# A change to a kernel

A Trainium2 kernel in raw Bass. Each change is traced through the code before it is run; then its result is given, and at the end why.

## The inputs

From the reference program:

~~~python
kernel_name = 'mk_macaron_d2_jaxref_r8_5c6e75'
~~~

The reference program's inputs, by name, type and shape:

~~~text
L0_attn_x: float32 [8, 512, 128]
L0_attn_A: float32 [32, 32]
L0_attn_Bm: float32 [32, 32]
L0_attn_C: float32 [128, 32]
L0_attn_D: float32 [128]
L0_attn_W_in: float32 [32, 128]
L0_attn_b_in: float32 [32]
L0_ffn_gate_w: float32 [8, 128]
L0_ffn_w1: float32 [8, 128, 512]
L0_ffn_b1: float32 [8, 512]
L0_ffn_w2: float32 [8, 512, 128]
L0_ffn_b2: float32 [8, 128]
L1_attn_w_qkv: float32 [128, 384]
L1_attn_w_out: float32 [128, 128]
L1_ffn_ln_gamma: float32 [128]
L1_ffn_ln_beta: float32 [128]
L1_ffn_mu: float32 [128, 16, 16]
L1_ffn_scale: float32 [1]
L1_ffn_w1: float32 [16, 128, 32]
L1_ffn_b1: float32 [16, 32]
L1_ffn_w2: float32 [16, 32, 128]
L1_ffn_b2: float32 [16, 128]
~~~

## The kernel

This version passes the check below. Parts that the changes do not touch are left out, as marked.

~~~python
from contextlib import ExitStack
import concourse.bass as bass
import numpy as np
from concourse import mybir
F32 = mybir.dt.float32
BF16 = mybir.dt.bfloat16
I32 = mybir.dt.int32
ALU = mybir.AluOpType
ACT = mybir.ActivationFunctionType
AX = mybir.AxisListType
P = 128
B, S, D = 8, 512, 128
T = B * S // P
TB = S // P
# ... lines 15 to 23 left out
H, DH = 16, 8
# ... lines 25 to 35 left out
R_COS, R_SIN, R_MQ, R_MK, R_ALL = 0, S, 2 * S, 2 * S + P, 2 * S + 2 * P
# ... lines 37 to 48 left out
def rotary_constants():
    c = np.zeros((P, R_ALL), np.float32)
    inv_freq = (1.0 / np.float32(10000.0) ** (np.arange(0, DH, 2, dtype=np.float32) / DH)).astype(np.float32)
    freqs = np.arange(S, dtype=np.float32)[None, :] * inv_freq[:, None]
    dim = (np.arange(P) // (H // 2)) % DH % (DH // 2)
    c[:, R_COS:R_COS + S] = np.cos(freqs)[dim]
    upper = (np.arange(P) // (H // 2)) % DH >= DH // 2
    c[:, R_SIN:R_SIN + S] = np.sin(freqs)[dim] * np.where(upper, 1, -1)[:, None]
# ... lines 57 to 62 left out
def peeled(engine, start, stop, body):
    body(start)
    with engine.Fori(start + 1, stop) as i:
        body(i)
class Chain:
    def __init__(self, engine, sem, n=0):
        self.engine, self.sem, self.n = engine, sem, n
# ... lines 70 to 77 left out
def build(nc, a, consts, rotary, out, xhat_dram, yrow_dram, stages="fsf"):
    ctx = ExitStack()
    with ctx:
# ... lines 81 to 97 left out
        xT = sb("xT", [P, 2, S])
        arena = sb("arena", [P, 2 * B * S])
# ... lines 100 to 182 left out
        cos, sin = rot[:, R_COS:R_COS + S], rot[:, R_SIN:R_SIN + S]
# ... lines 184 to 189 left out
        q_stack = [carve(arena, 4096 * i, (H, S), BF16) for i in range(2)]
        k_stack = [carve(arena2, 4096 * i, (H, S), BF16) for i in range(2)]
        prob_e = [carve(arena3, TB * E_LEN * i, (TB, E_LEN)) for i in range(2)]
        v_aug = [carve(arena4, 2048 * i, (TB, H, 32)) for i in range(2)]
        o_t = [carve(arena4, 4096 + 2048 * i, (TB, S)) for i in range(2)]
        raw = sb("raw", [P, 2, S])
        swapped = carve(arena2, 8192, (2, S))
        cut = sb("cut", [P, 2, 3, S], BF16)
        neg_m = sb("neg_m", [P, 2, TB, H])
        m_left = sb("m_left", [P, TB, DH])
        m_cut = sb("m_cut", [P, 2, TB, 3, H // 2], BF16)
        m_rows = carve(arena2, 10240, (2, S), BF16)[0:3 * H // 2]
        o_den = sb("o_den", [P, H])
        o_tok = carve(arena2, 9216, (TB, D))
        o_hd = arena2[:, 9728:9728 + S]
# ... lines 205 to 275 left out
        def setup_vector(dve, chain):
# ... lines 277 to 284 left out
            for w, n in ((0, 32), (1, 8)) if "f" in stages else ():
                v, left = bsplit[:, w, 0, 0:n], bsplit[:, w, 1, 0:n]
                part = [bparts[:, w, r, 0:n] for r in range(3)]
                chain(nc.vector.tensor_copy(part[0], v))
                chain(nc.vector.tensor_tensor(left, v, part[0], ALU.subtract))
                chain(nc.vector.tensor_copy(part[1], left))
                chain(nc.vector.tensor_tensor(part[2], left, part[1], ALU.subtract))
            dve.sem_inc(bias_cut, 1)
        def scan_setup_scalar(act):
# ... lines 294 to 302 left out
            act.sem_inc(placed_w, 1)
            for l in range(1, LEVELS):
# ... lines 305 to 307 left out
                act.sem_inc(pow_kept, 1)
# ... lines 309 to 328 left out
        def slots_unit_first(dve):
            dve.wait_ge(mixw_in, MIXW)
            nc.vector.tensor_tensor(mu_t[:, 0], mu[:], mu[:], ALU.mult).then_inc(mix_set[0], 1)
# ... lines 332 to 338 left out
        def slots_unit_last(dve, chain):
# ... lines 340 to 342 left out
            nc.vector.tensor_tensor(mu[:], mu[:], mu_t[:, 1], ALU.mult).then_inc(mix_set[3], 1)
# ... lines 344 to 350 left out
        def stats_take(dve, n, g):
            if n == len(stages) or ("take", n, g) in taken:
                return
            taken.add(("take", n, g))
# ... lines 355 to 364 left out
            nc.vector.tensor_tensor(st[:, 2, c], me, mo, ALU.add)
            nc.vector.tensor_tensor(st[:, 3, c], me, mo, ALU.subtract)
            stats_chain(nc.vector.tensor_tensor(st[:, 4, c], m2e, m2o, ALU.add))
            nc.vector.tensor_scalar(mean[:, c], st[:, 2, c], 0.5, None, ALU.mult)
            stats_chain(nc.vector.scalar_tensor_tensor(st[:, 5, c], st[:, 3, c], float(P // 4), st[:, 3, c], ALU.mult, ALU.mult))
            stats_chain(nc.vector.tensor_tensor(st[:, 6, c], st[:, 4, c], st[:, 5, c], ALU.add))
            scale, shift = ((1.0 + EPS) / P, EPS * EPS) if stages[n] == "m" else (1.0 / P, EPS)
            nc.vector.tensor_scalar(st[:, 7, c], st[:, 6, c], scale, shift, ALU.mult, ALU.add).then_inc(var_sem, 1)
        def stats_root(act, n, g):
            if n == len(stages) or ("root", n, g) in taken:
                return
            taken.add(("root", n, g))
# ... lines 377 to 379 left out
        def stats_finish(dve, n, g):
            if n == len(stages) or ("finish", n, g) in taken:
                return
            taken.add(("finish", n, g))
# ... lines 384 to 386 left out
            nc.vector.scalar_tensor_tensor(shift_by[:, c], mean[:, c], -1.0, rstd[:, c], ALU.mult, ALU.mult).then_inc(ready_sem, 1)
# ... lines 388 to 422 left out
        def ffn(n):
# ... lines 424 to 440 left out
            def vector(dve):
# ... lines 442 to 445 left out
                over_e = lambda v: v.unsqueeze(1).to_broadcast([P, E, T])
                over_t = lambda v: v.unsqueeze(2).to_broadcast([P, E, T])
                top, esum, prob, first, dest, lane, row = (r_t[:, k, :] for k in range(7))
                em = cst[:, C_EM:C_EM + E * T].rearrange("p (e t) -> p e t", e=E)
                chain(nc.vector.tensor_reduce(top, by_token(r_log[:]), AX.X, ALU.max))
                nc.vector.tensor_tensor(r_exp[:], r_log[:], over_e(top), ALU.subtract).then_inc(s["log_ready"], 1)
                chain(nc.vector.tensor_tensor(r_eq[:], r_log[:], over_e(top), ALU.is_equal))
                chain(nc.vector.tensor_tensor(r_scan[:], r_eq[:], em, ALU.mult))
# ... lines 454 to 457 left out
                chain(nc.vector.tensor_reduce(esum, by_token(r_log[:]), AX.X, ALU.add))
                chain(nc.vector.reciprocal(prob, esum))
                chain(nc.vector.tensor_scalar(prob, prob, 0.5, None, ALU.mult))
# ... lines 461 to 465 left out
                nc.vector.tensor_tensor_scan(flat(r_scan[:]), one, flat(r_tot[:]), 0.0, ALU.mult, ALU.add)
                chain(nc.vector.tensor_reduce(cnt, r_tot[:], AX.X, ALU.add))
                chain(nc.vector.tensor_scalar(r_ei[:, 0, :], cnt, float(P - 1), None, ALU.add))
                chain(nc.vector.tensor_scalar(r_ei[:, 1, :], r_ei[:, 0, :], 7, None, ALU.logical_shift_right))
                chain(nc.vector.tensor_copy(tiles, r_ei[:, 1, :]))
                nc.vector.tensor_tensor_scan(tiles_to, one[:, 0:E], tiles, 0.0, ALU.mult, ALU.add)
                chain(nc.vector.tensor_tensor_scan(cnt_to, one[:, 0:E], cnt, 0.0, ALU.mult, ALU.add))
                nc.vector.tensor_tensor(r_a, tiles_to, tiles, ALU.subtract)
                chain(nc.vector.tensor_tensor(r_b, cnt_to, cnt, ALU.subtract))
                chain(nc.vector.scalar_tensor_tensor(off, r_a, float(P), r_b, ALU.mult, ALU.subtract))
                chain(nc.vector.tensor_tensor(r_scan[:], r_scan[:], r_tot[:], ALU.subtract))
                chain(nc.vector.tensor_tensor(r_scan[:], r_scan[:], over_t(off), ALU.add))
                chain(nc.vector.tensor_tensor(flat(r_scan[:]), flat(r_scan[:]), bank[3][:, 0:256], ALU.add))
                chain(nc.vector.tensor_tensor(r_scan[:], r_scan[:], r_one[:], ALU.mult))
                chain(nc.vector.tensor_reduce(dest, by_token(r_scan[:]), AX.X, ALU.add))
# ... lines 481 to 489 left out
                ramp = cst[:, C_TILE:C_TILE + ROWS].unsqueeze(1).to_broadcast([P, T, ROWS])
                tcol = cst[:, C_TCOL:C_TCOL + T].unsqueeze(2).to_broadcast([P, T, ROWS])
                chain(nc.vector.tensor_tensor(tile_hot[:, 2], ramp, row.unsqueeze(2).to_broadcast([P, T, ROWS]), ALU.is_equal))
                nc.vector.tensor_tensor(tile_hot[:, 0], tile_hot[:, 2], tcol, ALU.mult)
                nc.vector.tensor_scalar(tile_hot[:, 1], tile_hot[:, 2], cst[:, C_P1:C_P1 + 1], None, ALU.mult).then_inc(s["hot_ready"], 1)
                ends = r_e[0:1, 2, :].unsqueeze(1).to_broadcast([1, ROWS, E])
                tile_no = cst[0:1, C_TILE:C_TILE + ROWS].unsqueeze(2).to_broadcast([1, ROWS, E])
                chain(nc.vector.tensor_tensor(expert_cmp[:], ends, tile_no, ALU.is_le))
                chain(nc.vector.tensor_reduce(expert_f[:], expert_cmp[:], AX.X, ALU.add))
# ... lines 499 to 502 left out
                chain(nc.vector.scalar_tensor_tensor(token, inv[:, 0:ROWS], float(P), inv[:, ROWS:], ALU.mult, ALU.add))
                chain(nc.vector.tensor_scalar(pad, token, 0.0, float(NOWHERE), ALU.is_equal, ALU.mult))
                nc.vector.tensor_scalar(gather_row[:], token, -1.0, 0.0, ALU.add, ALU.max)
                nc.vector.scalar_tensor_tensor(scatter_row[:], token, -1.0, pad, ALU.add, ALU.add).then_inc(s["rows_ready"], 1)
# ... lines 507 to 527 left out
                for g in range(GROUPS):
                    dve.wait_ge(back[g], at["back"][g] + 16)
                    for t in range(GT * g, GT * g + GT):
                        nc.vector.scalar_tensor_tensor(x[:, t, :], yback[:, t, :], prob[:, t:t + 1], x[:, t, :],
                                                       ALU.mult, ALU.add).then_inc(x_done[n + 1], 1)
# ... lines 533 to 647 left out
        def scan(n):
            s = {k: sem(f"s{n}_{k}") for k in (
                "v normed turned xT_ready u_mm u_kept ub_mm level_mm level_done d_added y_mm").split()}
            at = dict.fromkeys(s, 0)
            def vector(dve):
# ... lines 653 to 656 left out
                for l in range(LEVELS):
                    for g in range(2):
                        dve.wait_ge(s["level_mm"], 2 * l + g + 1)
                        dve.wait_ge(s["level_done"], 2 * l + g + 1)
                        nc.vector.tensor_tensor(half(state, g), half(state, g), bank[6 + g][:], ALU.add).then_inc(s["level_done"], 1)
                for b in range(B):
# ... lines 663 to 665 left out
                    nc.vector.tensor_tensor(tiles, tiles, bank[4 + b % 4][:], ALU.add).then_inc(x_done[n + 1], TB)
# ... lines 667 to 670 left out
            def gpsimd(pool):
                pool.wait_ge(scanw_in, 16 * (2 + 3 * NJ))
                with pool.Fori(0, B) as b:
                    pool.wait_ge(s["normed"], TB * b + TB)
                    tiles = x[:, bass.ds(TB * b, TB), :]
                    pool.tensor_tensor(tiles, tiles, d_rep[:].unsqueeze(1).to_broadcast([P, TB, D]), ALU.add).then_inc(s["d_added"], 1)
# ... lines 677 to 727 left out
        def mix(n):
            s, at = mix_sems, {k: v * stages[:n].count("m") for k, v in MIX_COUNTS.items()}
            def centre_vector(dve, g):
                dve.wait_ge(ready_sem, GROUPS * n + g + 1)
                for t in range(GT * g + BY_ACT, GT * g + GT):
                    nc.vector.tensor_scalar(xn[:, t, :], x[:, t, :], mean[:, t:t + 1], rstd[:, t:t + 1],
                                            ALU.subtract, ALU.mult).then_inc(s["centered_v"], 1)
            after_finish[n] = centre_vector
            def vector(dve):
# ... lines 737 to 740 left out
                for b in range(B):
                    dve.wait_ge(s["scaled"], at["scaled"] + b + 1)
                    tiles = xn[:, TB * b:TB * b + TB, :]
                    nc.vector.tensor_tensor(tiles, tiles, beta[:].unsqueeze(1).to_broadcast([P, TB, D]), ALU.add).then_inc(s["xn"], 1)
                norm, unit = st[:, 3, :], st[:, 4, :]
                for half in range(2):
# ... lines 747 to 750 left out
                    nc.vector.tensor_scalar(unit[:, c], unit[:, c], mscale[:, 0:1], None, ALU.mult).then_inc(s["unit_ready"], 1)
# ... lines 752 to 767 left out
                def keep_in(b):
                    dve.wait_ge(s["in_mm"], at["in_mm"] + b + 1)
                    dve.wait_ge(s["weights"], at["weights"] + b + 1)
                    for j in range(2):
                        nc.vector.tensor_scalar(slot_in[:, j, :], bank[1][:, j * D:j * D + D], inv_d[:, bass.ds(b, 1), j:j + 1], None,
                                                ALU.mult).then_inc(s["in_kept"], 1)
# ... lines 774 to 789 left out
                chain(nc.vector.tensor_scalar(inv_c[:], inv_c[:], 0.5, None, ALU.mult))
                chains["m"] = chain.n
                for h in range(2):
                    for j in range(2):
                        dve.wait_ge(s["out_mm"], at["out_mm"] + 2 * h + j + 1)
                        nc.vector.tensor_tensor(slot_out[:, h, 4 * j:4 * j + 4, :], bank[2 + 2 * h + j][:].rearrange("p (b d) -> p b d", b=4),
                                                mb2[:, h, :].unsqueeze(1).to_broadcast([P, 4, D]), ALU.add).then_inc(s["out_kept"], 1)
                for b in range(B):
                    dve.wait_ge(s["y_mm"], at["y_mm"] + b + 1)
                    for k in range(TB):
                        t = TB * b + k
                        nc.vector.scalar_tensor_tensor(x[:, t, :], bank[Y_BANK[b % 4]][:, k * D:k * D + D], inv_c[:, t:t + 1], x[:, t, :],
                                                       ALU.mult, ALU.add).then_inc(x_done[n + 1], 1)
# ... lines 803 to 805 left out
            def gpsimd(pool):
                pool.wait_ge(mixw_in, MIXW)
                for b in range(B):
# ... lines 809 to 814 left out
                    pool.tensor_tensor(tiles, tiles, gamma[:].unsqueeze(1).to_broadcast([P, TB, D]), ALU.mult).then_inc(s["scaled"], 1)
                def units(b):
# ... lines 817 to 821 left out
                    pool.tensor_tensor(xh[:, TB * h:TB * h + TB, :], xn[:, tiles, :], st[:, 4, tiles].unsqueeze(2).to_broadcast([P, TB, D]),
                                       ALU.mult).then_inc(s["unit"], 1)
# ... lines 824 to 935 left out
                    for m in range(2):
                        pe.wait_ge(s[f"kept_c{m}"], at[f"kept_c{m}"] + b + 1)
                        for k in range(2):
                            for j in range(2):
                                c = SLOTS * k + P * j
                                last = pe.transpose(bank[6 + m][:, c:c + P], disp_s[:, h, j, (2 * m + k) * P:(2 * m + k + 1) * P], ident)
                        last.then_inc(s[f"turn_d{m}"], 1)
                def slots_in(b, h):
                    for m in range(2):
                        pe.wait_ge(s[f"kept_d{m}"], at[f"kept_d{m}"] + b + 1)
                    for j in range(2):
                        for k in range(TB):
                            last = pe.matmul(bank[1][:, j * D:j * D + D], disp[:, h, k, j * P:j * P + P], xn[:, bass.ds(TB * b + k, 1), :],
                                             start=(k == 0), stop=(k == TB - 1))
                    last.then_inc(s["in_mm"], 1)
                def turn_slots(b):
                    pe.wait_ge(s["in_kept"], at["in_kept"] + 2 * b + 2)
                    if later(b):
                        pe.wait_ge(s["slotT"], at["slotT"] + b)
                    for j in range(2):
                        last = pe.transpose(bank[1][:, SLOTS + j * P:SLOTS + j * P + P], slot_in[:, j, :], ident)
                    last.then_inc(s["in_turned"], 1)
                def step(b, h):
                    turn_tokens(b + 1, 1 - h)
                    if later(b):
                        turn_slots(b - 1)
                    turn_c(b, h)
                    logits_c(b + 1, 1 - h)
                    turn_d(b, h)
                    logits_d(b + 1, 1 - h)
                    slots_in(b, h)
                turn_tokens(0, 0)
                logits_c(0, 0)
                logits_d(0, 0)
                step(0, 0)
                step(1, 1)
                step(2, 0)
                with pe.Fori(1, 3) as i:
                    step(2 * i + 1, 1)
                    step(2 * i + 2, 0)
                turn_slots(6)
                turn_c(7, 1)
                turn_d(7, 1)
                slots_in(7, 1)
                turn_slots(7)
                pe.wait_ge(s["slotT"], at["slotT"] + B)
                pe.wait_ge(mixw_in, MIXW)
                for g in range(MG):
                    if g >= 2:
                        pe.wait_ge(s["h_gelu"], at["h_gelu"] + MG * (g - 1))
                    for q in range(MG):
                        last = pe.matmul(bank[g % 2][MH * q:MH * q + MH, 0:P], mw1[:, MG * g + q, :],
                                         slotT[:, MG * g + q].rearrange("p b s -> p (b s)"), start=True, stop=True)
                    last.then_inc(s["h_mm"], 1)
                for h in range(2):
                    pe.wait_ge(s["h_gelu"], at["h_gelu"] + MG * (2 * h + 2))
                    for j in range(2):
                        for b in range(4 * j, 4 * j + 4):
                            for g in (2 * h, 2 * h + 1):
                                r = 64 * (g % 2)
                                last = pe.matmul(bank[2 + 2 * h + j][r:r + 64, (b % 4) * D:(b % 4) * D + D],
                                                 hid_diag[:, g, b].rearrange("p q s -> p (q s)"), mw2[:, g, :], start=True, stop=True)
                        last.then_inc(s["out_mm"], 1)
                pe.wait_ge(s["out_kept"], at["out_kept"] + 4)
                for b in range(B):
                    if b >= 4:
                        pe.wait_ge(x_done[n + 1], TB * (b - 3))
                    for k in range(TB):
                        for j in range(2):
                            last = pe.matmul(bank[Y_BANK[b % 4]][:, k * D:k * D + D], combT[:, j, b, k * P:k * P + P], slot_out[:, j, b, :],
                                             start=(j == 0), stop=(j == 1))
                    last.then_inc(s["y_mm"], 1)
            return dict(sync=lambda sp: None, vector=vector, scalar=scalar, tensor=tensor, gpsimd=gpsimd)
# ... lines 1009 to 1021 stand in the diff
            def active(i, step):
                if not isinstance(i, int):
                    return True
                lo, hi = RANGE[step if step in RANGE else step[0]]
                return lo <= i <= hi
            before = {}
            count = 0
            for i in range(-1, B + 2):
                before[i] = count
                count += sum(active(i, step) for _, step in STEPS)
            def uses_before(i):
                return before[i] if isinstance(i, int) else before[2] + len(STEPS) * (i - 2)
            def odd_jobs(i, hh):
                base = uses_before(i)
                for k, (slot, step) in enumerate(st for st in STEPS if active(i, st[1])):
                    if slot == hh:
                        yield step, base + k
            def maxing(i):
                return not isinstance(i, int) or 0 <= i < B
            def exping(i):
                return not isinstance(i, int) or 1 <= i <= B
            SUM_BLOCKS = {1: (0,), 2: (1,), 3: (2, 3)}
            def groups(i, hh):
                if hh % 4:
                    g = hh // 4 - 1
                    b = i - 1
                    if g < 0:
                        g, b = 3, i - 2
                    if not isinstance(i, int) or 0 <= b < B:
                        yield b, g, 4 * b + g
            MAX_UNITS = ((0, (3,)), (1, (2, 0)), (2, (1,)))
            UNITS = {}
            for hh in range(H):
                UNITS[hh] = [("a", hh, hh + hh // 2)]
                if hh % 2:
                    UNITS[hh].append(("b", hh, hh + hh // 2 + 1))
            N_UNITS = H + H // 2
            def turns(engine, body):
                for i in (-1, 0, 1):
                    body(i, i % 2)
                with engine.Fori(1, 3) as r:
                    for par in range(2):
                        body(2 * r + par, par)
                for i in range(6, B + 2):
                    body(i, i % 2)
            def tensor(pe):
                pe.wait_ge(att_w, 1)
                def step_(i, par, step, m):
                    nxt = 1 - par
                    to = bank[7]
                    if m is not None and not (isinstance(m, int) and m == 0):
                        pe.wait_ge(s["misc_read"], m)
                    if step == "xt":
                        for k in range(TB):
                            pe.wait_ge(s["normed"], TB * (i + 1) + k + 1)
                            last = pe.transpose(to[:, k * P:k * P + P], xh[:, 4 * nxt + k, :], ident)
                    elif step[0] == "p":
                        last = pe.matmul(to[:], wqk[:, int(step[1]), :], xT[:, nxt, :], start=True, stop=True)
                    elif step == "v":
                        for k in range(TB):
                            last = pe.matmul(to[:, k * P:k * P + P], xT[:, par, k * P:k * P + P], wqkv[:, 2 * D:], start=True, stop=True)
                    elif step[0] == "m":
                        half = int(step[1])
                        pe.wait_ge(s["m_cut"], 2 * i + 1 if half == 0 else 2 * i)
                        for k in range(TB):
                            last = pe.transpose(to[0:3 * HALF, :].bitcast(BF16)[:, k * P:k * P + P],
                                                m_cut[:, half, k].rearrange("p c h -> p (c h)"), ident_bf[:])
                    elif step[0] == "n":
                        pe.wait_ge(s["sums_read"], TB * (i - 1))
                        k = int(step[1])
                        for g in range(TB):
                            last = pe.transpose(to[:, g * P:g * P + P], o_t[par][:, g, k * P:k * P + P], ident)
                    elif step == "to":
                        for k in range(TB):
                            last = pe.transpose(to[:, k * P:k * P + P], o_tok[:, k, :], ident)
                    elif step == "wo":
                        for k in range(TB):
                            last = pe.matmul(to[:, k * P:k * P + P], o_hd[:, k * P:k * P + P], wout[:], start=True, stop=True)
                    last.then_inc(s["misc_mm"], 1)
                def maxima(i, par, hh, unit, blocks):
                    half = hh // HALF
                    if hh % HALF == 0 and unit == 0:
                        pe.wait_ge(stack_in[half], 16 * 2 * len(Q_PART) * (i + 1))
                    number = 3 * (H * i + hh) + unit
                    to = bank[number % 2 if isinstance(i, int) else (3 * hh + unit) % 2]
                    if not (isinstance(i, int) and number < 2):
                        pe.wait_ge(s["max_read"], number - 1)
                    for col, k in zip((0, 3 * P), blocks):
                        n_keys = (k + 1) * P
                        pe.matmul(to[:, col:col + n_keys], q_stack[par][0:STACK, hh, k * P:k * P + P], k_stack[par][0:STACK, hh, 0:n_keys],
                                  start=True, stop=False)
                        last = pe.matmul(to[:, col + k * P:col + n_keys], ident_bf[:], mask_q[:], start=False, stop=True)
                    last.then_inc(s["max_mm"], 1)
                def exponents(i, par, hh, which):
                    prev = 1 - par
                    rows = STACK + 3
                    if hh % HALF == 0:
                        pe.wait_ge(m_in[hh // HALF], 16 * i)
                    for kind, h, u in UNITS[hh][which:which + 1]:
                        number = N_UNITS * (i - 1) + u
                        b0 = 2 + 2 * (u % 2)
                        if not (isinstance(i, int) and number < 2):
                            pe.wait_ge(s["prob"], number - 1)
                        for head, k, to in (((h, 0, bank[b0][:]), (h, 1, bank[b0 + 1][:, 0:3 * P]), (h, 3, bank[b0 + 1][:, 3 * P:])) if kind == "a"
                                            else ((h - 1, 2, bank[b0][:, 0:2 * P]), (h, 2, bank[b0][:, 2 * P:]))):
                            pe.matmul(to, k_stack[prev][0:rows, head, k * P:k * P + P], q_stack[prev][0:rows, head, k * P:], start=True, stop=False)
                            last = pe.matmul(to[:, 0:P], ident_bf[:], mask_k[:], start=False, stop=True)
                        last.then_inc(s["exp_mm"], 1)
                def sums(b, g, number, vpar, blocks):
                    if blocks[0] == 0:
                        pe.wait_ge(s["prob"], N_UNITS * b + 6 * g + 6)
                        pe.wait_ge(s["values"], b + 1)
                        if later(number):
                            pe.wait_ge(s["sums_read"], number)
                    for k in blocks:
                        for j in range(4):
                            last = pe.matmul(bank[6][32 * j:32 * j + 32, k * P:], v_aug[vpar][:, k, 4 * g + j, :],
                                             prob_e[g % 2][:, j, E_AT[k]:E_AT[k] + S - k * P], start=(k == 0), stop=(k == TB - 1))
                    if blocks[-1] == TB - 1:
                        last.then_inc(s["sums_mm"], 1)
                def body(i, par):
                    for hh in range(H):
                        for turn, (unit, blocks) in enumerate(MAX_UNITS):
                            if maxing(i):
# ... lines 1146 to 1152 stand in the diff
                                for step, m in odd_jobs(i, hh):
                                    step_(i, par, step, m)
                turns(pe, body)
            def vector(dve):
                chain = Chain(dve, s["v"])
                if n == stages.index("a"):
                    dve.wait_ge(attw_in, 48)
                    nc.vector.tensor_copy(ident_bf[:], ident)
                    nc.vector.tensor_copy(mask_q[:], rot[:, R_MQ:R_MQ + P])
                    nc.vector.tensor_copy(mask_k[:], rot[:, R_MK:R_MK + P])
                    for m in range(2):
                        w = wqkv[:, m * D:m * D + D].rearrange("p (a h d) -> p a d h", a=2, d=DH)
                        for half in range(2):
                            last = nc.vector.tensor_copy(wqk[:, m, :].rearrange("p (a d h) -> p a d h", a=2, d=DH)[:, half], w[:, half])
# ... lines 1167 to 1172 stand in the diff
                                frm = bank[number % 2 if isinstance(i, int) else (3 * hh + unit) % 2]
                                dve.wait_ge(s["max_mm"], number + 1)
                                for col, k in zip((0, 3 * P), blocks):
                                    last = nc.vector.tensor_reduce(neg_m[:, par, k, hh:hh + 1], frm[:, col:col + (k + 1) * P], AX.X, ALU.max, negate=True)
                                last.then_inc(s["max_read"], 1)
                            if hh % HALF == HALF - 1:
                                half = hh // HALF
                                dve.wait_ge(s["max_read"], 3 * (H * i + hh) + 3)
                                v = neg_m[:, par, :, HALF * half:HALF * half + HALF]
                                c = [m_cut[:, half, :, r, :] for r in range(3)]
                                for op in ((c[0], v), (m_left[:], v, c[0]), (c[1], m_left[:]), (c[2], m_left[:], c[1])):
                                    if len(op) == 2:
                                        ins = nc.vector.tensor_copy(*op)
                                    else:
                                        ins = nc.vector.tensor_tensor(*op, ALU.subtract)
                                    last = ins.then_inc(s["den"], 1)
                                    den_count[0] += 1
                                    dve.wait_ge(s["den"], den_at(i))
                                dve.sem_inc(s["m_cut"], 1)
                        for step, m in odd_jobs(i, hh):
                            if step[0] == "m":
                                half = int(step[1])
                                dve.wait_ge(s["misc_mm"], m + 1)
                                prior = (i - 1 if half else i)
                                if not (isinstance(prior, int) and prior < 1):
                                    dve.wait_ge(m_in[half], 16 * prior)
                                nc.vector.tensor_copy(m_rows[:, half, :], bank[7][0:3 * HALF, :].bitcast(BF16)[:, 0:S]).then_inc(s["m_rows"], 1)
                                dve.wait_ge(s["m_rows"], rows_count(i, half))
                                dve.sem_inc(s["misc_read"], 1)
                            elif step[0] == "n":
                                k = int(step[1])
                                dve.wait_ge(s["misc_mm"], m + 1)
                                got = bank[7][:].rearrange("p (h c) -> p h c", c=32)
                                nc.vector.reciprocal(o_den[:], got[:, :, DH]).then_inc(s["den"], 1)
                                den_count[0] += 1
                                dve.wait_ge(s["den"], den_at(i))
                                nc.vector.tensor_tensor(o_tok[:, k, :].rearrange("p (h c) -> p h c", c=DH), got[:, :, 0:DH],
                                                        o_den[:].unsqueeze(2).to_broadcast([P, H, DH]), ALU.mult).then_inc(s["misc_read"], 1)
                            elif step == "wo":
                                dve.wait_ge(s["misc_mm"], m + 1)
                                tiles = x[:, bass.ds(TB * (i - 2), TB), :]
                                nc.vector.tensor_tensor(tiles, tiles, bank[7][:].rearrange("p (k d) -> p k d", k=TB), ALU.add).then_inc(x_done[n + 1], TB)
                                dve.wait_ge(x_done[n + 1], TB * (i - 1))
                                dve.sem_inc(s["misc_read"], 1)
                den_count = [0]
                den_base = {}
                def den_at(i):
                    if isinstance(i, int):
                        return den_count[0]
                    return den_count[0] + 24 * (i // 2 - 1) if False else den_loop(i)
                def den_loop(i):
                    return loop_den[0] + den_count[0] - loop_den[1]
                def rows_count(i, half):
# ... lines 1226 to 1233 stand in the diff
                        loop_den[0] = den_count[0] + 24 * (r - 1)
                        for par in range(2):
                            body(2 * r + par, par)
                        assert den_count[0] - loop_den[1] == 24
                    den_count[0] += 24
                    for i in range(6, B + 2):
                        if i == B + 1:
                            for g in range(GROUPS - 1):
                                stats_after(dve, n + 1, g)
                        body(i, i % 2)
                    stats_after(dve, n + 1, GROUPS - 1)
                turns_v()
            def scalar(act):
                for g in range(GROUPS):
                    stats_root(act, n, g)
                act.wait_ge(ready_sem, GROUPS * n + GROUPS)
                def body(i, par):
                    if i == B + 1 if isinstance(i, int) else False:
                        for g in range(GROUPS - 1):
                            stats_root(act, n + 1, g)
                    nxt = 1 - par
                    for hh in range(H):
                        if hh == 0 and active(i, "xt"):
                            if not (isinstance(i, int) and i < 1):
                                act.wait_ge(s["misc_mm"], uses_before(i) - 1)
                            for k in range(TB):
                                t = bass.ds(TB * (i + 1) + k, 1)
                                nc.scalar.activation(xh[:, 4 * nxt + k, :], x[:, t, :], ACT.Identity, bias=shift_by[:, t],
                                                     scale=rstd[:, t]).then_inc(s["normed"], 1)
                        if exping(i):
                            for kind, h, u in UNITS[hh]:
                                number = N_UNITS * (i - 1) + u
                                b0 = 2 + 2 * (u % 2)
                                g = hh // 4
                                if hh % 4 == 0 and kind == "a" and not (isinstance(i, int) and 4 * (i - 1) + g - 1 < 1):
                                    act.wait_ge(s["sums_mm"], 4 * (i - 1) + g - 1)
                                act.wait_ge(s["exp_mm"], number + 1)
                                if kind == "a":
                                    frm = psum_pair[u % 2]
                                    to = prob_e[g % 2][:, h % 4, 0:2 * S]
                                else:
                                    frm = bank[b0][:].rearrange("p (h c) -> p h c", h=2)
                                    to = prob_e[g % 2][:, h % 4 - 1:h % 4 + 1, E_AT[2]:E_AT[2] + 2 * P]
                                nc.scalar.activation(to, frm, ACT.Exp, scale=DH ** -0.5).then_inc(s["prob"], 1)
                        for b, g, number in groups(i, hh):
                            if hh % 4 != 3:
                                continue
                            vpar = par if g == 3 else 1 - par
                            act.wait_ge(s["sums_mm"], number + 1)
                            nc.scalar.copy(o_t[vpar][:, g, :], bank[6][:]).then_inc(s["sums_read"], 1)
                        for step, m in odd_jobs(i, hh):
                            if step == "xt":
                                act.wait_ge(s["misc_mm"], m + 1)
                                nc.scalar.copy(xT[:, nxt, :], bank[7][:]).then_inc(s["misc_read"], 1)
                            elif step[0] == "p":
                                r = int(step[1])
                                act.wait_ge(s["misc_mm"], m + 1)
                                if later(i + 1):
                                    act.wait_ge(s["rope_read"], i + 1)
                                nc.scalar.copy(raw[:, r, :], bank[7][:]).then_inc(s["misc_read"], 1)
                            elif step == "v":
                                act.wait_ge(s["misc_mm"], m + 1)
                                act.wait_ge(s["set_up"], 6)
                                nc.scalar.copy(v_aug[par][:, :, :, 0:DH], bank[7][:].rearrange("p (k h d) -> p k h d", k=TB, h=H)).then_inc(s["values"], 1)
                                act.wait_ge(s["values"], i + 1)
                                act.sem_inc(s["misc_read"], 1)
                            elif step == "to":
                                act.wait_ge(s["misc_mm"], m + 1)
                                nc.scalar.copy(o_hd[:], bank[7][:]).then_inc(s["misc_read"], 1)
                turns(act, body)
            def gpsimd(pool):
                if n and stages[n - 1] == "m":
                    pool.wait_ge(mix_sems["h_mm"], MG * stages[:n].count("m"))
                elif n:
                    pool.wait_ge(x_done[n], T)
                pool.wait_ge(zeroed, 2)
                setup = Chain(pool, s["set_up"])
                for i in range(2):
                    setup(pool.memset(k_stack[i][32:64].rearrange("p h t -> p (h t)").bitcast(F32), ONE_ONE))
                for i in range(2):
                    setup(pool.memset(v_aug[i][:], 0.0))
                    setup(pool.memset(v_aug[i][:, :, :, DH:DH + 1], 1.0))
                for b in (1, 2):
                    rotate(pool, pool, b)
                with pool.Fori(3, 7) as b:
                    rotate(pool, pool, b)
                rotate(pool, pool, 7)
            def rotate(pool, issue, b):
                off = [k for k, st in enumerate(x for x in STEPS if active(b - 1, x[1])) if st[1] == "p1"][0]
# ... lines 1323 to 1346 stand in the diff
                pool.sem_inc(s["rope_read"], 1)
                pool.sem_inc(s["parts"], 1)
            def sync(sp):
                sp.wait_ge(s["set_up"], 2)
                def maximum(b, par, half):
                    sp.wait_ge(s["m_rows"], 2 * b + 1 + half)
                    sp.dma_start(q_stack[par][STACK:STACK + 3, HALF * half:HALF * half + HALF, :], m_rows[:, half, :]).then_inc(m_in[half], 16)
                def swap(i):
                    off = [k for k, st in enumerate(x for x in STEPS if active(i, x[1])) if st[1] == "p1"][0]
                    sp.wait_ge(s["misc_read"], uses_before(i) + off + 1)
                    for r in range(4):
                        to = 32 * (r ^ 1)
                        sp.dma_start(swapped[to:to + 32], raw[32 * r:32 * r + 32]).then_inc(swap_in, 16)
                def stack(b, par, half):
                    if half == 0:
                        sp.wait_ge(s["parts"], b + 1)
                    if not (isinstance(b, int) and b < 2):
                        sp.wait_ge(s["exp_mm"], N_UNITS * (b - 2) + N_UNITS // 2 * (half + 1))
                    for r in range(len(Q_PART)):
                        for m, to, part in ((0, q_stack, Q_PART), (1, k_stack, K_PART)):
                            sp.dma_start(to[par][DH * r:DH * r + DH, HALF * half:HALF * half + HALF, :],
                                         cut[64 * half:64 * half + 64, m, part[r], :]).then_inc(stack_in[half], 16)
                def body(i, par):
                    if not isinstance(i, int) or 1 <= i <= B:
                        maximum(i - 1, 1 - par, 1)
                    if active(i, "xt"):
                        swap(i)
                    if maxing(i):
                        maximum(i, par, 0)
                    if active(i, "xt"):
                        for half in range(2):
                            stack(i + 1, 1 - par, half)
                turns(sp, body)
            return dict(sync=sync, vector=vector, scalar=scalar, tensor=tensor, gpsimd=gpsimd)
        kinds = {"f": ffn, "s": scan, "m": mix, "a": attention}
        parts = [kinds[k](n) for n, k in enumerate(stages)]
        block = ctx.enter_context(nc.Block())
        @block.sync
        def _(sp):
            load_sync(sp)
            for part in parts:
                part["sync"](sp)
            to = out.rearrange("b (k p) d -> p (b k) d", p=P)
            for g in range(GROUPS):
                sp.wait_ge(x_done[len(stages)], GT * g + GT)
                sp.dma_start(to[:, GT * g:GT * g + GT, :], x[:, GT * g:GT * g + GT, :]).then_inc(stored_out, 16)
            sp.wait_ge(stored_out, 16 * GROUPS)
        @block.scalar
        def _(act):
            load_scalar(act)
            for part in parts:
                part["scalar"](act)
        @block.vector
        def _(dve):
            for g in range(GROUPS):
                stats_after(dve, 0, g)
            setup_vector(dve, Chain(dve, sem("setup_v")))
            if early:
                slots_unit_first(dve)
            for part in parts:
                part["vector"](dve)
        @block.gpsimd
        def _(pool):
            setup_gpsimd(pool)
            for part in parts:
                part["gpsimd"](pool)
        @block.tensor
        def _(pe):
            setup_tensor(pe)
            for part in parts:
                part["tensor"](pe)
STAGES = "fsfmam"
def kernel(**inputs):
    import concourse.bacc as bacc
# ... lines 1421 to 1426 left out
    out = nc.dram_tensor("out", (B, S, D), F32, kind="ExternalOutput").ap()
    xhat_dram = nc.dram_tensor("xhat_rows", (B * S, D), F32).ap()
    yrow_dram = nc.dram_tensor("result_rows", (B * S, D), F32).ap()
    build(nc, {k[3:]: v for k, v in ap.items()}, ap["in_consts"], ap["in_rotary"], out, xhat_dram, yrow_dram, STAGES)
    return run_bass_kernel_spmd(nc, [arrays], core_ids=[0]).results[0]["out"]
~~~

## The check

Each version is built for the chip and then run in the instruction-level simulator with its race detector on. The run must end, and the outputs must be finite and agree with the reference within bounds. A version can fail by a data race, a semaphore race, a deadlock, NaN or inf, wrong values, a read of memory that it has not written, or a refusal by the build. The simulator fills memory that was never written with NaN and refuses most reads of bytes that still belong to an earlier tile.

## Change 1, to the kernel above

~~~diff
--- before.py
+++ after.py
@@ -1009,13 +1009,13 @@
         def attention(n):
             s = {k: sem(f"a{n}_{k}") for k in (
                 "v normed misc_mm misc_read rope_v parts max_mm max_read exp_mm "
-                "prob values sums_mm sums_read m_cut m_rows den set_up rope_read tick".split())}
+                "prob values sums_mm sums_read m_cut m_rows den set_up rope_read sines".split())}
             stack_in = [sem(f"a{n}_stack_in{i}") for i in range(2)]
             m_in = [sem(f"a{n}_m_in{i}") for i in range(2)]
             swap_in = sem(f"a{n}_swap_in")
             at = dict.fromkeys(s, 0)
             HALF = H // 2
-            STEPS = ((0, "xt"), (1, "m1"), (2, "p0"), (3, "p1"), (7, "n0"), (8, "n1"), (9, "m0"),
+            STEPS = ((0, "xt"), (1, "p0"), (2, "p1"), (3, "m1"), (7, "n0"), (8, "n1"), (9, "m0"),
                      (10, "n2"), (11, "n3"), (12, "to"), (13, "wo"), (15, "v"))
             RANGE = {"x": (-1, B - 2), "p": (-1, B - 2), "m1": (1, B), "m0": (0, B - 1), "n": (2, B + 1), "t": (2, B + 1),
                      "w": (2, B + 1), "v": (0, B - 1)}
@@ -1146,7 +1146,7 @@
                                 maxima(i, par, hh, unit, blocks)
                             if exping(i) and turn < len(UNITS[hh]):
                                 exponents(i, par, hh, turn)
-                            if turn == 1:
+                            if turn == 0:
                                 for b, g, number in groups(i, hh):
                                     sums(b, g, number, par if g == 3 else 1 - par, SUM_BLOCKS[hh % 4])
                             if turn == (1 if hh % 2 == 0 else 2):
@@ -1167,6 +1167,9 @@
                     last.then_inc(att_w, 1)
                 def body(i, par):
                     for hh in range(H):
+                        if hh == 6 and active(i, "xt"):
+                            dve.wait_ge(swap_in, 16 * 4 * (i + 2))
+                            nc.vector.tensor_tensor(swapped[:], swapped[:], sin.unsqueeze(1).to_broadcast([P, 2, S]), ALU.mult).then_inc(s["sines"], 1)
                         if maxing(i):
                             for unit, blocks in MAX_UNITS:
                                 number = 3 * (H * i + hh) + unit
@@ -1226,8 +1229,9 @@
                     return 2 * i if half else 2 * i + 1
                 loop_den = [0, 0]
                 def turns_v():
+                    body(-1, 1)
                     rotate(dve, nc.vector, 0)
-                    for i in (-1, 0, 1):
+                    for i in (0, 1):
                         body(i, i % 2)
                     with dve.Fori(1, 3) as r:
                         loop_den[1] = den_count[0]
@@ -1323,24 +1327,23 @@
                 pool.wait_ge(s["misc_read"], uses_before(b - 1) + off + 1)
                 pool.wait_ge(swap_in, 16 * 4 * (b + 1))
                 for m in range(2):
+                    issue.tensor_tensor(raw[:, m, :], raw[:, m, :], cos, ALU.mult).then_inc(s["rope_v"], 1)
+                pool.wait_ge(s["sines"], b + 1)
+                for m in range(2):
                     part = [cut[:, m, r, :] for r in range(3)]
-                    done = 14 * b + 7 * m + 2
+                    done = 12 * b + 5 * m + 2
                     v, w = raw[:, m, :], swapped[:, m, :]
-                    issue.tensor_tensor(v, v, cos, ALU.mult).then_inc(s["rope_v"], 1)
-                    issue.tensor_tensor(w, w, sin, ALU.mult).then_inc(s["rope_v"], 1)
                     pool.wait_ge(s["rope_v"], done)
-                    issue.tensor_tensor(v, v, w, ALU.add).then_inc(s["rope_v"], 1)
-                    pool.wait_ge(s["rope_v"], done + 1)
                     if m == 0 and later(b):
                         for half in range(2):
                             pool.wait_ge(stack_in[half], 16 * 2 * len(Q_PART) * b)
-                    pool.sem_inc(s["tick"], 1)
-                    issue.tensor_copy(part[0], v).then_inc(s["rope_v"], 1)
+                    issue.tensor_tensor(part[0], v, w, ALU.add).then_inc(s["rope_v"], 1)
+                    pool.wait_ge(s["rope_v"], done + 1)
+                    issue.tensor_tensor(v, v, w, ALU.add).then_inc(s["rope_v"], 1)
                     pool.wait_ge(s["rope_v"], done + 2)
+                    issue.tensor_tensor(part[1], v, part[0], ALU.subtract).then_inc(s["rope_v"], 1)
+                    pool.wait_ge(s["rope_v"], done + 3)
                     issue.tensor_tensor(v, v, part[0], ALU.subtract).then_inc(s["rope_v"], 1)
-                    pool.wait_ge(s["rope_v"], done + 3)
-                    pool.sem_inc(s["tick"], 1)
-                    issue.tensor_copy(part[1], v).then_inc(s["rope_v"], 1)
                     pool.wait_ge(s["rope_v"], done + 4)
                     issue.tensor_tensor(part[2], v, part[1], ALU.subtract).then_inc(s["rope_v"], 1)
                     pool.wait_ge(s["rope_v"], done + 5)
~~~

### Trace

1. Hunks in order.
 - Semaphore `tick` becomes `sines`.
 - `STEPS`: p0 and p1 move to slots 1 and 2, and m1 moves to slot 3 (bank 7, `misc_mm`, `misc_read`, `m_rows`).
 - PE `sums` moves from turn 1 to turn 0 (bank 6, `prob_e`, `v_aug`).
 - DVE `body` gains, at hh 6, `swapped *= sin` behind `swap_in`, incrementing `sines`.
 - `turns_v` runs `body(-1, 1)` before `rotate(dve, nc.vector, 0)`.
 - `rotate` drops the sine multiply and the two copies, waits on `sines`, and counts 12 per block on `rope_v`.

2. Names. The printed lines that used `tick` were its two `sem_inc` lines, both removed, and no printed line waited on it. So no wait is lost with it. `sines` has one incrementer (DVE) and one wait, `pool.wait_ge(s["sines"], b + 1)`.

3. `rope_v` arithmetic. Block 0: two cos multiplies give 2. For m=0, `done = 2`; the ops part0, v+w, part1, v-part0, part2 bring 3, 4, 5, 6, 7, awaited as done+1 to done+5. For m=1, `done = 5 + 2 = 7`, ending at 12. Block 1 starts at 12: cos gives 14, and `done = 12 + 2 = 14`. Block 7 ends at 96. Every wait needs all increments issued so far, so none can be met by a different one.

4. `rope_v` is incremented by DVE for block 0 and by Pool afterwards. Can Pool's cos for block 1 add early? Pool first waits for `misc_read` of p1 in body 0. ACT copies p0 there only after `act.wait_ge(s["rope_read"], i + 1)` = 1, and that increment follows DVE's last `rope_v` wait. The two are ordered.

5. Hazards inside `rotate`. part0 = bf16(v+w) reads v and w; then v is overwritten behind done+1. part1 = v - part0 reads v; v is overwritten behind done+3. part2 reads v and part1 behind done+4. The arithmetic is the old split with the rounding folded into the outputs of the add (part0) and the subtract (part1), so the values agree. The Trainium skill warns that Pool instructions are not a barrier between Q7 cores; a semaphore wait stands between each dependent pair.
 The two cos multiplies touch different `raw[:, m, :]`, and both are awaited by `done` at m=0. The first write of `cut` still follows the `stack_in` waits, which stand before part0.

6. New operand. `swapped` is [P, 2, S] and sin [P, S] is broadcast to [P, 2, S]: fp32, SBUF, both from partition 0, so the two-quadrant hang rule does not apply. The DVE wait on `attw_in` precedes the reads of `rot`, as the mask copies from `rot` right after it show. `swapped` lies at arena2 words 8192 to 9215; `o_tok` starts at 9216, so the write stays inside.

7. Is `swapped` complete at the DVE multiply? Body -1 waits for 64: four DMAs of 16, the full count. Body 0 waits for 128, body 3 for 320, body 6 for 512. Could a later swap fill the count early? The next swap waits on p1's `misc_read`, which needs ACT's `rope_read` wait, which needs the previous `rotate`, which waited for the previous full count. The same chain orders the overwriting DMA after both the DVE multiply and Pool's last read of w. Pool's in-place cos on `raw` comes after `swap_in`, so the swap DMA has finished reading.

8. Does DVE at hh 6 deadlock? First trip: body -1 has only xt, p0, p1 active. DVE's `att_w` increment precedes `turns_v`, so PE can run; ACT reads p0 without a rope wait because i+1 = 0. SP issues swap(-1), DVE multiplies, and `rotate(…, 0)` follows with `sines` at 1. In the old order `rotate` came first and `sines` would never have come; the moved `body(-1, 1)` closes that.
 Body 0: PE maxima need `stack_in` for block 0, supplied through `parts` 1 after that `rotate`; DVE reaches body 0 only then. p0 and p1 run at PE hh 1 and 2, the swap follows, and DVE passes hh 6.

9. Middle trip, i=3. SP's order is `maximum(2, …, 1)`, then `swap(3)`, so the swap needs `m_rows` ≥ 6, which is m1 of body 3. m1 sits at hh 3: PE needs `m_cut` ≥ 6 (set at hh 15 of body 2) and p1's read by ACT at hh 2. DVE handles m1 at hh 3, before its hh 6 wait, and waits for `m_in[1]` ≥ 32, the DMA for block 1 issued in body 2. ACT's p0 wait `rope_read` ≥ 4 needs `rotate(3)`, whose `sines` ≥ 4 came from DVE body 2, hh 6.
 SP must first clear stack(3, half 1) of body 2, which needs `exp_mm` ≥ 48, the end of PE body 2 and before DVE's wait here. So the graph only points backwards.

10. Is m1 at hh 3 late for its consumer? `exponents` at hh 8 waits `m_in[1]` ≥ 16·i, and SP sends that DMA before swap(i). PE has issued m1 by hh 3. While DVE waits at hh 6, PE may stall on `max_read`, but nothing the swap needs is behind that stall.

11. Step numbering. `odd_jobs`, `swap` and `rotate` all enumerate `STEPS` through `active`, so p1's offset becomes 2 everywhere, symbolic bodies 2 to 5 included, where all twelve steps are active. PE's `misc_read` ≥ m before p0 now means xt has been copied to `xT`. Bank 7 stays strictly handed over: each writer waits for the preceding reader. `rows_count` still sees m1 (2i) before m0 (2i+1).

12. `sums` at turn 0. At hh = 4g+5 the wait is `prob` ≥ 24b+6g+6, units of heads up to 4g+3, whose exponents PE issued one or more heads earlier. `sums_read` ≥ number needs ACT's copy at hh 4g+3 of the preceding group, whose sums end at PE hh 4g+3, turn 0. ACT produces its own exponents of that head before waiting on `sums_mm`, and PE's turn-0 sums do not need that head's second unit. For g=3, at hh 1 to 3 of the next body, the needed units are all from the body before, and `values` ≥ b+1 from two bodies earlier. `prob_e[g % 2]` reuse remains under ACT's `sums_mm` wait.

13. Last trips. Body 6 does the swap and multiply for block 7 (`sines` = 8), and `rotate(pool, pool, 7)` waits for 8. Bodies 7 to 9 lack xt, so the new wait is skipped. The `den` count is untouched, as the new op does not increment it, so the assertion of 24 per loop trip still holds.

14. Forecast. The riskiest new access is the DVE in-place write of `swapped`, between SP's DMA and Pool's read; `dve.wait_ge(swap_in, 16 * 4 * (i + 2))` and `pool.wait_ge(s["sines"], b + 1)` close it, and `rope_read` closes the reuse. The riskiest ordering, hh 6 against the later m1, resolves because m1 is at hh 3. No fault was met, so the version is expected to pass; the residue is the builder's unseen treatment of the removed `tick` increments.

Verdict before the run: it passes the check (chance of passing: 88 in 100).

### Result

The version passed the check.

## Why change 1 passed

A near version failed with a data race:

~~~text
RaceCondition: Single-core race (core 0)
WRITE(raw) without proper synchronization with prior op READ(raw) that updates a4_swap_in to 80, but this WRITE only waited on a4_swap_in >= 64. The prior op is SDMA packets on HWDGE queue of SP (qSPDynamicHW) engines 0,1,2,3,4,5,6,7,8,9,10,11,12,13,14,15 (#97 on engine 0).
Prior Instruction I-197 :  SP DMACopy wait:S[a4_misc_read]>=6 out=[dt.float32@arena2_set+352256:[[10752, 32], [1, 1024]]] in=[dt.float32@raw_set:[[1024, 32], [1, 1024]]] queue=qSPDynamicHW mode=Copy oob_is_err=True cce_op=AluOpType.bypass single_packet=False ant_dge_precooked=False  update:S[a4_swap_in]+=16
[cut]
~~~

From that version to this one:

~~~diff
--- before.py
+++ after.py
@@ -1326,4 +1326,5 @@
                 off = [k for k, st in enumerate(x for x in STEPS if active(b - 1, x[1])) if st[1] == "p1"][0]
                 pool.wait_ge(s["misc_read"], uses_before(b - 1) + off + 1)
+                pool.wait_ge(swap_in, 16 * 4 * (b + 1))
                 for m in range(2):
                     issue.tensor_tensor(raw[:, m, :], raw[:, m, :], cos, ALU.mult).then_inc(s["rope_v"], 1)
~~~

The place most easily broken is `raw`. SP's `swap` reads it by DMA into `swapped`, and `rotate` now overwrites it in place with the cos multiplies before its wait on `sines`. The line `pool.wait_ge(swap_in, 16 * 4 * (b + 1))` keeps this right.

The near version lacks only that line. Its message shows a DMA waiting `a4_misc_read` >= 6, which is the swap of body 0: three uses before it, p1 at offset 2, plus 1. That DMA reads `raw` and raises `a4_swap_in` to 80. The writer is likely Pool's cos multiply for block 1. Its `misc_read` wait shows that ACT has filled `raw`, not that the swap has read it. The 64 it knew of likely came through `rope_read`, behind DVE's wait in body -1. `sines` >= 2 implies 128, but it stands after the cos multiplies.

With the line, Pool waits for 128 at b = 1, the full count of both swaps. For block 0 on DVE the line repeats the hh 6 wait for 64. The kernel before the change had the same line ahead of cos.

The deciding rule, from the code and the message, is that an engine's in-place write must follow the completion of the DMA reading those bytes, shown here by the full completion count on `swap_in`. The Trainium skill's DMA page states that only the full increment shows completion.

On a chip. No chip run of this version is shown, and a pass in the simulator leaves that open.

The trace in hindsight. The forecast was right. Step 7 decided it with "Pool's in-place cos on `raw` comes after `swap_in`", the ordering whose absence made the near version race. Step 14 named the write of `swapped` as the riskiest access, while the near run broke on `raw`; step 7 had closed both. The recounts agree: `rope_v` ends at 96, `swap_in` reaches 512, `sines` reaches 8, and `den` adds 24 per loop trip. The pass settles in the simulator the doubts about deadlock at hh 6 and the removed `tick` increments. Steps 4 and 7 rest on `later`, whose definition is left out, and step 6 on the unprinted allocations of `rot` and `arena2`.

To carry over. When an in-place multiply is moved ahead of a wait on another engine's step, check that a wait for the full completion count of every DMA still reading that buffer stands before the write. A semaphore showing that the buffer was filled does not show that the DMA has read it.
